# A change to a kernel

A Trainium2 kernel in raw Bass for eight cores. Each change is traced through the code before it is run; then its result is given, and at the end why.

## The inputs

From the reference program:

~~~python
kernel_name = 'mk_decoder_postln_d2_seqx_r8_d0ede3'
~~~

The reference program's inputs, by name, type and shape, before any split over the cores:

~~~text
x: float32 [16, 64, 512]
ctx_4096: float32 [16, 64, 512]
L0_attn_weight_qkv: float32 [6144, 512]
L0_attn_weight_proj: float32 [512, 4096]
L0_xattn_Wq: float32 [512, 512]
L0_xattn_bq: float32 [512]
L0_xattn_Wk: float32 [512, 512]
L0_xattn_bk: float32 [512]
L0_xattn_Wv: float32 [512, 512]
L0_xattn_bv: float32 [512]
L0_xattn_interference: float32 [16, 4, 4]
L0_xattn_amp: float32 [1]
L0_xattn_Wo: float32 [512, 512]
L0_xattn_bo: float32 [512]
L0_ffn_W_base: float32 [512, 512]
L0_ffn_b_base: float32 [512]
L0_ffn_W_router: float32 [8, 512]
L0_ffn_b_router: float32 [8]
L0_ffn_lora_A: float32 [8, 512, 16]
L0_ffn_lora_B: float32 [8, 16, 512]
L1_attn_Wq: float32 [4096, 512]
L1_attn_Wk: float32 [1024, 512]
L1_attn_Wv: float32 [1024, 512]
L1_attn_Wo: float32 [512, 4096]
L1_xattn_Wq: float32 [512, 512]
L1_xattn_bq: float32 [512]
L1_xattn_Wk: float32 [512, 128]
L1_xattn_bk: float32 [128]
L1_xattn_Wv: float32 [512, 128]
L1_xattn_bv: float32 [128]
L1_xattn_Wo: float32 [512, 512]
L1_xattn_bo: float32 [512]
L1_ffn_router_w: float32 [512, 16]
L1_ffn_router_b: float32 [16]
L1_ffn_router_bias: float32 [16]
L1_ffn_ew1: float32 [16, 512, 128]
L1_ffn_eb1: float32 [16, 128]
L1_ffn_ew2: float32 [16, 512, 128]
L1_ffn_eb2: float32 [16, 128]
L1_ffn_ew3: float32 [16, 128, 512]
L1_ffn_eb3: float32 [16, 512]
L1_ffn_sw1: float32 [512, 256]
L1_ffn_sb1: float32 [256]
L1_ffn_sw2: float32 [512, 256]
L1_ffn_sb2: float32 [256]
L1_ffn_sw3: float32 [256, 512]
L1_ffn_sb3: float32 [512]
~~~

## The kernel

This version passes the check below. Parts that the changes do not touch are left out, as marked.

~~~python
from contextlib import ExitStack
import numpy as np
import concourse.bass as bass
from concourse import mybir
F32 = mybir.dt.float32
F32R = mybir.dt.float32r
ALU = mybir.AluOpType
ACT = mybir.ActivationFunctionType
AX = mybir.AxisListType
CORES = 8
P = 128
SEQ_A, SEQ_B, DM = 16, 64, 512
BATCHES = SEQ_A // CORES
KC = DM // P
GROUPS, QPG, HD = 8, 4, 128
HEADS = GROUPS * QPG
SB = SEQ_B
KEYS = SEQ_A * SEQ_B
PAIR_KEYS = 2 * SEQ_A
PAIRS = SEQ_B // 2
QUARTERS = 4
QUARTER_PAIRS = PAIRS // QUARTERS
# ... lines 23 to 25 left out
BLOCK = 1024
# ... lines 27 to 30 left out
def wait(engine, semaphore, value):
    if value > 0:
        engine.wait_ge(semaphore, value)
# ... lines 34 to 37 left out
def bcast(ap, dim, n):
    shape = list(ap.shape)
    shape.insert(dim, n)
    return ap.unsqueeze(dim).broadcast_to(shape)
class WeightStream:
# ... lines 43 to 52 left out
    def block(self, width, used_by, split=False):
# ... lines 54 to 72 left out
    def high(self, act, n):
        m, w = self.split_at[n], self.widths[n]
        self.arrived(act, n)
        if m >= SPLIT_SLOTS:
            act.wait_ge(*self.used_by[self.split[m - SPLIT_SLOTS]])
        self.nc.scalar.copy(self.w_hi[:, m % SPLIT_SLOTS, 0:w], self.raw[:, n % RAW_SLOTS, 0:w]).then_inc(self.hi_done, 1)
    def low(self, dve, n):
        m, w = self.split_at[n], self.widths[n]
        dve.wait_ge(self.hi_done, m + 1)
        dve.tensor_tensor(self.w_lo[:, m % SPLIT_SLOTS, 0:w], self.raw[:, n % RAW_SLOTS, 0:w],
                          self.w_hi[:, m % SPLIT_SLOTS, 0:w].bitcast(F32), ALU.subtract).then_inc(self.lo_done, 1)
# ... lines 84 to 91 left out
    def columns(self, n, start, stop):
        return self.raw[:, n % RAW_SLOTS, start:stop]
class Core:
    def __init__(self, nc, ctx, d):
        self.nc, self.d = nc, d
        sb = lambda name, shape, dt=F32: ctx.enter_context(nc.sbuf_tensor(name, shape, dt))
        self.stream = WeightStream(nc, ctx, d["weights"])
        self.x = sb("x", [P, DM])
        self.xT = sb("xT", [P, KC, P])
        self.ident = sb("ident", [P, P])
        self.ctx_raw = sb("ctx_raw", [P, KC, P])
        self.bank = ctx.enter_context(nc.psum_tensor("banks", [P, 8, 512], F32))
        self.sem = lambda name: nc.alloc_semaphore(name=name)
        self.norm_semaphores = [self.sem("norm_" + name) for name in Norm.NAMES]
        self.cross_semaphores = [self.sem("cross_" + name) for name in CrossAttention.NAMES]
        self.still = sb("still", [P, P])
        self.still_set = self.sem("still_set")
        self.eps = sb("eps", [P, 1])
# ... lines 110 to 112 left out
    def project(self, pe, out, blocks, n, start=True, stop=True, source=None, chunks=range(KC), norm=None):
        x = self.xT if source is None else source
        per_block = KC // len(blocks)
        for k in chunks:
# ... lines 117 to 120 left out
            col = k % per_block * n
# ... lines 122 to 124 left out
    def busy(self, pe, b, n):
        for _ in range(n):
            pe.matmul(self.bank[:, b, 0:P], self.still[:], self.still[:], start=True, stop=True, skip_group_check=True)
    def residual(self, pe, out, start):
        return pe.matmul(out, self.ident[:], self.x[:], start=start, stop=False, skip_group_check=True)
class Norm:
    CHAIN = 6
    NAMES = ("step", "dev_done", "normed", "turned", "x_front_done", "x_back_done")
    def __init__(self, core, ctx, name, i, out_bank, turn_banks, out_done):
# ... lines 134 to 140 stand in the diff
        self.rows_done, self.rows_turned = [(a, KC * (i + 1)) for a in (self.normed, self.turned)]
    def rows(self, dve):
        nc, x = self.nc, self.core.x
        dve.wait_ge(*self.out_done)
        nc.vector.bn_stats(self.stats[:], self.out).then_inc(self.step, 1)
# ... lines 146 to 154 left out
        dve.wait_ge(self.step, self.CHAIN * self.i + 5)
        nc.vector.scalar_tensor_tensor(out=self.rstd[:], in0=self.newton[:], scalar=1.5, in1=self.rstd[:],
                                       op0=ALU.add, op1=ALU.mult).then_inc(self.step, 1)
        dve.wait_ge(self.step, self.CHAIN * self.i + 6)
        for k in range(KC):
# ... lines 160 to 165 stand in the diff
        if after is not None:
            self.nc.scalar.activation(self.unused[:], self.mv[:, 1:2], after)
# ... lines 168 to 187 left out
    def __init__(self, core, ctx, name, widths, rows={}):
# ... lines 189 to 201 left out
class ColumnAttention:
    def __init__(self, core, ctx):
        self.core, self.nc = core, core.nc
        sb = lambda name, shape, dt=F32, where=ctx: where.enter_context(core.nc.sbuf_tensor(f"l0a_{name}", shape, dt))
# ... lines 206 to 208 left out
        self.prob = sb("prob", [P, QUARTERS, QUARTER_PAIRS, PAIR_KEYS])
        self.top, self.total, self.inv = [sb(n, [P, QUARTERS, QUARTER_PAIRS]) for n in ("top", "total", "inv")]
        self.oT_hi, self.oT_lo = [sb(n, [P, 2, QPG, P], F32R) for n in ("oT_hi", "oT_lo")]
        self.probT = sb("probT", [P, JS, P])
# ... lines 213 to 226 left out
        block = core.stream.block
        self.wq, self.wk = {}, {}
# ... lines 229 to 234 left out
        self.wv, self.wo = [], {}
# ... lines 236 to 241 left out
        self.last = (self.out_done, 2 * GROUPS)
    def sync(self, sp):
        core, d = self.core, self.core.d
# ... lines 245 to 257 left out
        core, bank, stream = self.core, self.core.bank, self.core.stream
# ... lines 259 to 278 left out
        def scores(q, j):
            wait(pe, self.masked, q - 1)
            for c in range(KC):
                for i in range(4):
                    pair = QUARTER_PAIRS * q + 4 * j + i
                    mm = pe.matmul(bank[i * PAIR_KEYS:(i + 1) * PAIR_KEYS, q % 2, j * P:(j + 1) * P],
                                   self.xkT[:, c, pair * PAIR_KEYS:(pair + 1) * PAIR_KEYS],
                                   self.qk[:, c, 4 * pair:4 * pair + 4, :].rearrange("p t h -> p (t h)"),
                                   start=c == 0, stop=c == KC - 1, skip_group_check=True, tile_position=(0, i * PAIR_KEYS))
            if j == 1:
                mm.then_inc(self.scores_done, 1)
# ... lines 290 to 297 left out
        def turn_probs(q):
            pe.wait_ge(self.prob_ready, q + 1)
            for j in range(2):
                mm = pe.transpose(bank[:, self.prob_bank(q), j * P:(j + 1) * P],
                                  self.prob[:, q, 4 * j:4 * j + 4, :].rearrange("p a b -> p (a b)"), core.ident[:])
            mm.then_inc(self.prob_turned, 1)
# ... lines 304 to 334 left out
        def output(g):
            pe.wait_ge(self.o_lo_done, g + 1)
            for h in range(QPG):
                if h % 2 == 0:
                    stream.ready(pe, self.wo[g][h // 2])
                w_hi, w_lo = stream.halves(self.wo[g][h // 2], h % 2 * DM, (h % 2 + 1) * DM)
                mm = three_pass(pe, bank[:, 2, :], self.oT_hi[:, g % 2, h, :], self.oT_lo[:, g % 2, h, :], w_hi, w_lo,
                                False, g == GROUPS - 1 and h == QPG - 1)
                if h % 2 == 1:
                    mm.then_inc(self.out_done, 1)
# ... lines 345 to 391 left out
        blocks = [n for pair in self.wo.values() for n in pair]
        return blocks[2:3] if g == 0 else blocks[2 * g + 1:2 * g + 3]
    def scalar(self, act):
        nc, bank, stream = self.nc, self.core.bank, self.core.stream
# ... lines 396 to 409 left out
        def exponent(q):
            act.wait_ge(self.shifted, q + 1)
            nc.scalar.activation(self.prob[:, q], self.prob[:, q], ACT.Exp, scale=float(HD) ** -0.5).then_inc(self.exp_done, 1)
# ... lines 413 to 438 left out
        nc, bank, stream = self.nc, self.core.bank, self.core.stream
# ... lines 440 to 453 left out
    def vector_softmax(self, dve):
        nc, bank = self.nc, self.core.bank
# ... lines 456 to 460 left out
        def shift(q):
            scores = bank[:, 2 + q % 2, 0:2 * P].rearrange("p (a b) -> p a b", b=PAIR_KEYS)
            dve.wait_ge(self.scores_turned, q + 1)
            nc.vector.tensor_reduce(self.top[:, q], scores, AX.X, ALU.max).then_inc(self.top_done, 1)
            dve.wait_ge(self.top_done, q + 1)
            nc.vector.tensor_tensor(self.prob[:, q], scores, bcast(self.top[:, q], 2, PAIR_KEYS), ALU.subtract).then_inc(self.shifted, 1)
# ... lines 467 to 487 left out
        nc, stream = self.nc, self.core.stream
# ... lines 489 to 496 left out
    def gpsimd(self, pool):
        nc = self.nc
        nc.gpsimd.memset(self.core.eps[:], EPS).then_inc(self.core.eps_set, 1)
        for q in range(QUARTERS):
            pool.wait_ge(self.inv_done, q + 1)
            nc.gpsimd.tensor_tensor(self.prob[:, q], self.prob[:, q], bcast(self.inv[:, q], 2, PAIR_KEYS), ALU.mult).then_inc(self.prob_ready, 1)
# ... lines 503 to 513 stand in the diff
            self.D = 1
        self.scale = float(8 if mixed else 16) ** -0.5
        sb = lambda n, shape, dt=F32: ctx.enter_context(core.nc.sbuf_tensor(f"{name}_{n}", shape, dt))
        self.NV = DM if mixed else P
        self.v_rows = sb("v_rows", [P, P])
        self.KT, self.VT, self.QT = [sb(n, [P, KC, P]) for n in ("KT", "VT", "QT")]
        self.Kmask = sb("Kmask", [P, KC, 4, P])
# ... lines 521 to 527 stand in the diff
        self.biases = small["biases"][:].rearrange("p (i c) -> p i c", i=3)
        if mixed:
            self.inter, self.amp, self.same = small["inter"][:].rearrange("p (c j) -> p c j", c=KC), small["amp"], small["same"]
        else:
# ... lines 532 to 540 stand in the diff
            self.wq = [block(BLOCK, (self.q_done, 1)) for _ in range(2)]
            self.wv = [block(BLOCK, (self.v_done, 1)) for _ in range(2)]
# ... lines 543 to 545 left out
        self.wo = [block(BLOCK, (self.out_done, self.once)) for _ in range(2)]
        self.last = (self.out_done, self.once)
# ... lines 548 to 560 stand in the diff
            if k % 2 == 0:
# ... lines 562 to 574 stand in the diff
            mm = self.project_turned(pe, 6, self.wv, core.ctx_raw, chunks, features)
        else:
            mm = core.project(pe, bank[:, 1, 0:self.NV], self.wv, self.NV, source=core.ctx_raw, chunks=chunks)
        if chunks[-1] == KC - 1:
            mm.then_inc(self.v_done, 1)
    def mix_keys(self, pe):
        bank = self.core.bank
# ... lines 582 to 586 left out
    def mix_values(self, pe):
        bank = self.core.bank
        pe.wait_ge(self.vT_done, self.once)
        for c in range(KC):
            mm = pe.matmul(bank[:, 6, c * P:(c + 1) * P], self.VT[:, c, :], self.mix[:, c, :], start=True, stop=True, skip_group_check=True)
        mm.then_inc(self.v_mixed, 1)
# ... lines 593 to 604 stand in the diff
                for b in range(2):
                    mm = pe.matmul(bank[b * SB:(b + 1) * SB, 2 * (w % 2) + i, 0:4 * SB],
# ... lines 607 to 630 stand in the diff
            if c is None:
                return
            pe.wait_ge(self.o_done, (self.once - 1) * KC + c + 1)
# ... lines 634 to 643 stand in the diff
                pe.wait_ge(self.qT_done, h + 1)
# ... lines 645 to 651 left out
        pe.wait_ge(self.k_ready, self.once)
        scores(0)
        scores(1)
        if self.mixed:
            self.project_values(pe, (1, 2))
# ... lines 657 to 670 stand in the diff
            pe.wait_ge(self.x_biased, 2)
            core.residual(pe, bank[:, 7, :], True)
            scores(2)
            core.busy(pe, 5, 5)
# ... lines 675 to 687 stand in the diff
        act.wait_ge(*self.small.loaded)
        if self.mixed:
            act.wait_ge(self.k_mixed, self.once)
# ... lines 691 to 714 left out
    def scalar(self, act):
        nc, core, bank = self.nc, self.core, self.core.bank
        if self.mixed:
# ... lines 718 to 753 stand in the diff
        dve.wait_ge(self.k_done, self.once)
        self.add_bias(self.KT, 0, 0, range(KC)).then_inc(self.kT_done, 1)
        if not self.mixed:
            dve.wait_ge(self.v_done, self.once)
            nc.vector.tensor_tensor(self.v_rows[:], bank[:, 1, 0:P], self.v_bias[:], ALU.add).then_inc(self.v_read, 1)
    def build_mix(self, dve):
        nc, core = self.nc, self.core
        dve.wait_ge(*self.small.loaded)
        if self.mixed:
            nc.vector.tensor_scalar(self.inter, self.inter, self.amp[:, 0:1], 0.1, ALU.mult, ALU.mult).then_inc(self.mix_step, 1)
            dve.wait_ge(self.mix_step, 1)
            for c in range(KC):
# ... lines 766 to 768 left out
                nc.vector.tensor_tensor(self.mix[:, c, :], self.mix[:, c, :], core.ident[:], ALU.add).then_inc(self.mix_step, 1)
    def add_bias(self, to, b, i, chunks):
        chunks = slice(chunks[0], chunks[-1] + 1)
        return self.nc.vector.tensor_tensor(to[:, chunks], self.core.bank[:, b, :].rearrange("p (c n) -> p c n", c=KC)[:, chunks],
# ... lines 773 to 804 stand in the diff
        nc.gpsimd.memset(self.Vmask[:], 0.0).then_inc(self.zeroed, 1)
# ... lines 806 to 815 stand in the diff
        sb = lambda n, shape, dt=F32: ctx.enter_context(core.nc.sbuf_tensor(f"{name}_{n}", shape, dt))
        sem = lambda n: core.sem(f"{name}_{n}")
        self.base_bias, self.router_bias, self.inv_k = small["base_bias"], small["router_bias"], small["inv_k"]
        self.z, self.top, self.run, self.weight = [sb(n, [P, E0]) for n in ("z", "top", "run", "weight")]
# ... lines 820 to 824 left out
        block = core.stream.block
# ... lines 826 to 828 left out
        self.last = (self.out_done, 1)
    def tensor(self, pe, norm):
        core, bank, stream = self.core, self.core.bank, self.core.stream
# ... lines 832 to 839 left out
        pe.matmul(bank[:, 7, :], self.hwT[:], stream.columns(self.w_up, 0, DM), start=False, stop=True,
                  skip_group_check=True).then_inc(self.out_done, 1)
    def scalar(self, act):
        nc, bank = self.nc, self.core.bank
# ... lines 844 to 846 left out
        nc, bank = self.nc, self.core.bank
# ... lines 848 to 864 left out
        nc, core = self.nc, self.core
# ... lines 866 to 868 left out
class RowAttention:
    NQK = (QPG + 1) * P
    def __init__(self, core, ctx, before, small):
        self.core, self.nc, self.before, self.small = core, core.nc, before, small
        sb = lambda name, shape, dt=F32: ctx.enter_context(core.nc.sbuf_tensor(f"l1a_{name}", shape, dt))
# ... lines 874 to 878 left out
        self.prob = sb("prob", [P, 2, QPG, SB])
        self.top, self.total, self.inv = [sb(n, [P, 2, QPG]) for n in ("top", "total", "inv")]
        self.probT = sb("probT", [P, 2, 2, P])
# ... lines 882 to 887 left out
        block = core.stream.block
        self.wq, self.wkv, self.wo = {}, {}, {}
# ... lines 890 to 895 left out
        self.last = (self.out_done, 2 * GROUPS)
# ... lines 897 to 899 left out
    def tensor(self, pe, cross, norm):
        core, bank, stream = self.core, self.core.bank, self.core.stream
        def project(g):
# ... lines 903 to 906 left out
            for k in range(KC):
# ... lines 908 to 911 left out
                for h in range(QPG):
                    col = k % 2 * DM + h * HD
# ... lines 914 to 918 left out
            for k in range(KC):
                col = k * 2 * HD
# ... lines 921 to 925 left out
        def scores(g):
            pe.wait_ge(self.rope_done, g + 1)
            wait(pe, self.shifted, g)
            pe.matmul(bank[:, 4, 0:QPG * SB].rearrange("p (h n) -> p h n", h=QPG), self.ident_r[:], bcast(self.mask_r[:], 1, QPG),
                      start=True, stop=False, skip_group_check=True)
            for h in range(QPG):
                for b in range(2):
                    mm = pe.matmul(bank[b * SB:(b + 1) * SB, 4, h * SB:(h + 1) * SB],
                                   self.qkT[:, g % 2, h * P + b * SB:h * P + (b + 1) * SB],
                                   self.qkT[:, g % 2, QPG * P + b * SB:QPG * P + (b + 1) * SB],
                                   start=False, stop=h == QPG - 1, skip_group_check=True)
            mm.then_inc(self.scores_done, 1)
        def turn_probs(g):
            pe.wait_ge(self.prob_ready, g + 1)
            wait(pe, self.probT_done, g)
            for j in range(2):
                mm = pe.transpose(bank[:, 5, j * P:(j + 1) * P], self.prob[:, g % 2, 2 * j:2 * j + 2, :].rearrange("p a b -> p (a b)"),
                                  core.ident[:])
            mm.then_inc(self.prob_turned, 1)
        def attend(g):
# ... lines 946 to 956 left out
        def output(g, halves=range(2)):
            pe.wait_ge(self.o_lo_done, g + 1)
            for half in halves:
                stream.ready(pe, self.wo[g][half])
                for h in (2 * half, 2 * half + 1):
                    w_hi, w_lo = stream.halves(self.wo[g][half], h % 2 * DM, (h % 2 + 1) * DM)
                    mm = three_pass(pe, bank[:, 7, :], self.oT_hi[:, g % 2, h, :], self.oT_lo[:, g % 2, h, :], w_hi, w_lo,
                                    False, g == GROUPS - 1 and h == QPG - 1)
                mm.then_inc(self.out_done, 1)
# ... lines 966 to 992 stand in the diff
            act.wait_ge(self.rope_read, g + 1)
            wait(act, self.av_done, 2 * (g - 2))
# ... lines 995 to 998 left out
        def read_attended(g):
            act.wait_ge(self.av_done, 2 * (g + 1))
            wait(act, self.out_done, 2 * (g - 1))
            nc.scalar.copy(*self.attended(self.oT_hi, g)).then_inc(self.o_hi_done, 1)
        act.wait_ge(*self.small.loaded)
        nc.scalar.copy(self.mask_r[:], self.small["mask"][:])
# ... lines 1005 to 1022 stand in the diff
    def vector(self, dve, cross):
        nc, bank, stream = self.nc, self.core.bank, self.core.stream
# ... lines 1025 to 1033 left out
        def low_attended(g):
            dve.wait_ge(self.o_hi_done, g + 1)
            to, src = self.attended(self.oT_lo, g)
            nc.vector.tensor_tensor(to, src, self.attended(self.oT_hi, g)[0].bitcast(F32), ALU.subtract).then_inc(self.o_lo_done, 1)
        dve.wait_ge(*self.small.loaded)
# ... lines 1039 to 1045 stand in the diff
            nc.vector.tensor_reduce(self.top[:, g % 2], scores, AX.X, ALU.max).then_inc(self.top_done, 1)
            dve.wait_ge(self.top_done, g + 1)
            wait(dve, self.prob_turned, g - 1)
            nc.vector.tensor_tensor(self.prob[:, g % 2], scores, bcast(self.top[:, g % 2], 2, SB), ALU.subtract).then_inc(self.shifted, 1)
            dve.wait_ge(self.exp_done, g + 1)
            nc.vector.tensor_reduce(self.total[:, g % 2], self.prob[:, g % 2], AX.X, ALU.add).then_inc(self.total_done, 1)
# ... lines 1052 to 1057 stand in the diff
                rope(g + 2)
        low_attended(GROUPS - 1)
# ... lines 1060 to 1073 left out
class RoutedExperts:
    STEPS = 1 + E1 // QUAD
    def __init__(self, core, ctx, name, before, small):
        self.core, self.nc, self.before, self.small = core, core.nc, before, small
        sb = lambda n, shape, dt=F32: ctx.enter_context(core.nc.sbuf_tensor(f"{name}_{n}", shape, dt))
# ... lines 1079 to 1091 left out
        block = core.stream.block
        self.wr = [block(KC * P, (self.r_done, 1))]
        self.w12, self.w3 = {}, {}
# ... lines 1095 to 1099 left out
        self.last = (self.y_done, self.STEPS)
        self.GATE_STEPS = 22
    def columns(self, s):
        return (slice(0, 2 * P), 2 * P) if s == 0 else (slice(2 * P + (s - 1) * DM, 2 * P + s * DM), DM)
    def tensor(self, pe, norm):
        core, bank, stream = self.core, self.core.bank, self.core.stream
# ... lines 1106 to 1119 left out
        def output(s):
            pe.wait_ge(self.hT_lo_done, s + 1)
            n = self.columns(s)[1] // P
            for e in range(n):
                if e % 2 == 0:
                    stream.ready(pe, self.w3[s][e // 2])
                hT = [a[:, s % 2, e * P:(e + 1) * P] for a in (self.hT_hi, self.hT_lo)]
                mm = three_pass(pe, bank[:, 7, :], *hT, *stream.halves(self.w3[s][e // 2], e % 2 * DM, (e % 2 + 1) * DM),
                                False, s == self.STEPS - 1 and e == n - 1)
            mm.then_inc(self.y_done, 1)
# ... lines 1130 to 1148 left out
        nc, bank, stream = self.nc, self.core.bank, self.core.stream
# ... lines 1150 to 1163 left out
    def vector(self, dve):
        nc, bank = self.nc, self.core.bank
# ... lines 1166 to 1178 left out
        def biased(s):
            col, n = self.columns(s)
            h1, h2 = (bank[:, 0, 0:n], bank[:, 0, n:2 * n]) if s == 0 else (bank[:, s % 2, :], bank[:, 2 + s % 2, :])
            dve.wait_ge(self.h_done, 2 * s + 2)
            wait(dve, self.hid_done, s - 1)
            nc.vector.tensor_tensor(self.a1[:, s % 2, 0:n], h1, self.b1[:, col], ALU.add).then_inc(self.a1_done, 1)
            nc.vector.tensor_tensor(self.a2[:, s % 2, 0:n], h2, self.b2[:, col], ALU.add).then_inc(self.a2_done, 1)
        def product(s):
# ... lines 1187 to 1193 left out
            for e in range(QUAD):
                h, expert = slice(e * P, (e + 1) * P), QUAD * (s - 1) + e
                ins = nc.vector.scalar_tensor_tensor(out=self.hid[:, s % 2, h], in0=self.a1[:, s % 2, h],
# ... lines 1197 to 1206 stand in the diff
        grouped = lambda a: a[:].rearrange("p (g i) -> p g i", g=G1)
        dve.wait_ge(*self.small.loaded)
# ... lines 1209 to 1224 left out
        biased(0)
        product(0)
# ... lines 1227 to 1236 stand in the diff
        pool.wait_ge(*self.small.loaded)
        pool.wait_ge(*norm_before.rows_turned)
        nc.gpsimd.tensor_tensor(core.x[:], core.x[:], self.sb3[:], ALU.add).then_inc(self.x_biased, 1)
def build(nc, d, out):
    with ExitStack() as ctx:
        core = Core(nc, ctx, d)
        cross_widths = {"biases": 3 * KC, "row_mask": 4, "bo": DM}
        small_x0 = Constants(core, ctx, "x0", {**cross_widths, "inter": KC * 4, "amp": 1, "same": 32})
        mix = ctx.enter_context(nc.sbuf_tensor("x0_mix", [P, KC, P], F32))
# ... lines 1246 to 1253 left out
        with ExitStack() as c1:
            cross0 = CrossAttention(core, c1, "x0", True, attn0.last, small_x0, mix)
# ... lines 1256 to 1263 left out
        norm_a1 = Norm(core, ctx, "norm_a1", 3, 7, (3, 5, 6, 0), attn1.last)
# ... lines 1265 to 1269 left out
        stream = core.stream
        with nc.Block() as block:
# ... lines 1272 to 1285 left out
                sp.dma_start(out, core.x[:]).then_inc(stored, 16)
                sp.wait_ge(stored, 16)
# ... lines 1288 to 1295 stand in the diff
                ffn0.tensor(pe, norm_x0)
# ... lines 1297 to 1306 left out
            def _(act):
# ... lines 1308 to 1313 left out
                ffn0.scalar(act)
# ... lines 1315 to 1320 stand in the diff
                for b in range(2):
# ... lines 1322 to 1367 left out
def out_blocks(w, g):
    heads = [w[:, (QPG * g + h) * HD:(QPG * g + h + 1) * HD].T for h in range(QPG)]
    return [side(heads[0], heads[1]), side(heads[2], heads[3])]
def _weight_blocks(n):
    blocks = []
# ... lines 1373 to 1386 left out
    blocks = []
# ... lines 1388 to 1390 left out
    low, router = n[f + "lora_A"].transpose(1, 0, 2).reshape(DM, P), np.repeat(n[f + "W_router"].T, R0, axis=1)
# ... lines 1392 to 1424 left out
    inv = 1.0 / 500000.0 ** (np.arange(0, HD, 2, dtype=np.float32) / HD)
    wavelen = 2.0 * np.pi / inv
    low, high = 1024 / 1.0, 1024 / 4.0
# ... lines 1428 to 1493 left out
~~~

## The check

Each version is built for the chip and then run in the instruction-level simulator with its race detector on. The run must end, and the outputs must be finite and agree with the reference within bounds. A version can fail by a data race, a semaphore race, a deadlock, NaN or inf, wrong values, a read of memory that it has not written, or a refusal by the build. The simulator fills memory that was never written with NaN and refuses most reads of bytes that still belong to an earlier tile.

## Change 1, to the kernel above

~~~diff
--- before.py
+++ after.py
@@ -134,7 +134,7 @@
         self.core, self.nc, self.i = core, core.nc, i
         sb = lambda n, shape: ctx.enter_context(core.nc.sbuf_tensor(f"{name}_{n}", shape, F32))
         self.stats, self.mv = sb("stats", [P, 6]), sb("mv", [P, 2])
-        self.neg_half, self.dev, self.rstd, self.newton, self.unused = [sb(n, [P, 1]) for n in ("neg_half", "dev", "rstd", "newton", "unused")]
+        self.neg_half, self.dev, self.rstd, self.newton, self.unused, self.idle = [sb(n, [P, 1]) for n in ("neg_half", "dev", "rstd", "newton", "unused", "idle")]
         self.step, self.dev_done, self.normed, self.turned, self.x_front_done, self.x_back_done = core.norm_semaphores
         self.out, self.turn_banks = core.bank[:, out_bank, :], [core.bank[:, b, 0:P] for b in turn_banks]
         self.out_done = out_done
@@ -160,6 +160,8 @@
             part = slice(k * P, (k + 1) * P)
             nc.vector.tensor_scalar(x[:, part], self.out[:, part], self.mv[:, 0:1], self.rstd[:, 0:1],
                                     ALU.subtract, ALU.mult).then_inc(self.normed, 1)
+    def prepare(self, act):
+        self.nc.scalar.activation(self.idle[:], self.core.eps[:], ACT.Sqrt)
     def root(self, act, after=None):
         act.wait_ge(self.step, self.CHAIN * self.i + 2)
         self.nc.scalar.activation(self.dev[:], self.mv[:, 1:2], ACT.Sqrt, bias=self.core.eps[:]).then_inc(self.dev_done, 1)
@@ -503,11 +505,11 @@
 class CrossAttention:
     NAMES = ("mix_step", "k_done", "v_done", "q_done", "v_read", "kT_done", "vT_done", "qT_done", "k_mixed", "v_mixed", "q_mixed", "k_ready",
              "q_front_ready", "q_back_ready", "zeroed", "v_masked", "scores_done", "top_done", "shifted", "exp_done", "total_done",
-             "inv_done", "prob_ready", "prob_turned", "probT_ready", "av_done", "o_done", "out_done",
-             "x_biased")
+             "inv_done", "prob_ready", "last_ready", "prob_turned", "probT_ready", "av_done", "o_done", "out_done",
+             "x_biased", "q_begun")
     def __init__(self, core, ctx, name, mixed, before, small, mix=None):
         self.core, self.nc, self.mixed, self.before, self.small, self.mix = core, core.nc, mixed, before, small, mix
-        self.unit_rows, self.q_bank = (32, 1) if mixed else (64, 2)
+        self.unit_rows, self.q_banks = (32, (1, 1, 3, 3)) if mixed else (64, (2, 4, 4, 4))
         self.places = 0 if mixed else 4
         self.W, self.U, self.D = DM // self.unit_rows // 2, P // self.unit_rows, 8 if mixed else 16
         if mixed:
@@ -521,7 +523,7 @@
         self.Qmix = sb("Qmix", [P, KC, P]) if mixed else None
         self.Vmask = sb("Vmask", [P, 2, 2 * DM + 5 * self.D])
         self.prob = sb("prob", [P, 4, 8, SB])
-        self.probT = sb("probT", [P, 2, 4, P])
+        self.probT = sb("probT", [P, 3, 4, P])
         self.top, self.total, self.inv = [sb(n, [P, 4, 8]) for n in ("top", "total", "inv")]
         self.oT = sb("oT", [P, KC, P])
         self.row_mask, self.bo = small["row_mask"], small["bo"]
@@ -532,9 +534,9 @@
             self.v_bias = small["v_bias"]
         (self.mix_step, self.k_done, self.v_done, self.q_done, self.v_read, self.kT_done, self.vT_done, self.qT_done, self.k_mixed, self.v_mixed,
          self.q_mixed, self.k_ready, self.q_front_ready, self.q_back_ready, self.zeroed, self.v_masked, self.scores_done, self.top_done, self.shifted,
-         self.exp_done, self.total_done, self.inv_done, self.prob_ready, self.prob_turned, self.probT_ready, self.av_done,
-         self.o_done, self.out_done, self.x_biased) = core.cross_semaphores
-        self.once, self.past = (1, 0) if mixed else (2, DM // 32 // 2)
+         self.exp_done, self.total_done, self.inv_done, self.prob_ready, self.last_ready, self.prob_turned, self.probT_ready, self.av_done,
+         self.o_done, self.out_done, self.x_biased, self.q_begun) = core.cross_semaphores
+        self.once, self.past, self.steps_past = (1, 0, 0) if mixed else (2, DM // 32 // 2, DM // 32 // 2 + 1)
         block = core.stream.block
         self.wk = [block(BLOCK, (self.k_done, self.once)) for _ in range(2)]
         if mixed:
@@ -548,13 +550,21 @@
     def unit(self, w, i):
         c, u = divmod(2 * w + i, self.U)
         return slice(u * self.unit_rows, (u + 1) * self.unit_rows), c
+    def step(self, s):
+        return (s, (0, 1)) if s < self.W - 1 else (self.W - 1, (s - self.W + 1,))
+    def heads(self, a, s):
+        w, units = self.step(s)
+        return a[:, w % 4, 4 * units[0]:4 * units[-1] + 4]
+    def turned(self, s):
+        return self.core.bank[:, 4 if s < self.W else 0, :]
     def completes(self, w):
         return w * 2 // self.U if w >= 0 and (w + 1) * 2 % self.U == 0 else None
     def read_scores(self, w):
         return self.core.bank[:, 2 * (w % 2):2 * (w % 2) + 2, 0:4 * SB].rearrange("p i (u k) -> p i u k", u=4)
     def attended(self, c):
         return self.core.bank[:, 6 - c % 2, 0:P]
-    def project_turned(self, pe, b, blocks, source, chunks=range(KC), features=range(KC), norm=None):
+    def project_turned(self, pe, b, blocks, source, chunks=range(KC), features=range(KC), norm=None, first=None):
+        banks = [b] * KC if isinstance(b, int) else b
         for k in chunks:
             if norm is not None:
                 norm.ready(pe, k)
@@ -562,13 +572,17 @@
                 self.core.stream.ready(pe, blocks[k // 2])
             for f in features:
                 col = k % 2 * DM + f * P
-                mm = pe.matmul(self.core.bank[:, b, f * P:(f + 1) * P], self.core.stream.columns(blocks[k // 2], col, col + P),
-                               source[:, k, :], start=k == 0 and f == 0, stop=k == KC - 1, skip_group_check=True)
+                mm = pe.matmul(self.core.bank[:, banks[f], f * P:(f + 1) * P], self.core.stream.columns(blocks[k // 2], col, col + P),
+                               source[:, k, :], start=k == 0 and (f == 0 or banks[f] != banks[f - 1]), stop=k == KC - 1, skip_group_check=True)
+                if k == KC - 1 and f == first:
+                    mm.then_inc(self.q_begun, 1)
         return mm
-    def project_keys(self, pe):
+    def project_keys(self, pe, chunks=range(KC)):
         core = self.core
         pe.wait_ge(core.ctx_loaded, 16)
-        self.project_turned(pe, 0, self.wk, core.ctx_raw).then_inc(self.k_done, 1)
+        mm = self.project_turned(pe, 0, self.wk, core.ctx_raw, chunks)
+        if chunks[-1] == KC - 1:
+            mm.then_inc(self.k_done, 1)
     def project_values(self, pe, chunks=range(KC), features=range(KC)):
         core, bank = self.core, self.core.bank
         if self.mixed:
@@ -593,12 +607,11 @@
     def tensor(self, pe, norm):
         core, bank = self.core, self.core.bank
         queries = self.Qmix if self.mixed else self.QT
-        pP = bank[:, 4, :]
         def scores(w):
-            wait(pe, self.shifted, self.past + w - 1)
+            wait(pe, self.shifted, self.steps_past + w - 1)
             if self.mixed and w in (0, 4):
                 pe.wait_ge(self.q_back_ready if w else self.q_front_ready, 1)
-            if not self.mixed and w < 2:
+            if not self.mixed and w < 3:
                 pe.wait_ge(self.qT_done, w + 3)
             for i in range(2):
                 r, c = self.unit(w, i)
@@ -607,24 +620,30 @@
                                    queries[r, c, b * SB:(b + 1) * SB], self.Kmask[r, c, :, b * SB:(b + 1) * SB],
                                    start=True, stop=True, skip_group_check=True, tile_position=(r.start, b * SB))
             mm.then_inc(self.scores_done, 1)
-        def turn_probs(w):
-            pe.wait_ge(self.prob_ready, self.past + w + 1)
-            wait(pe, self.probT_ready, self.past + w)
-            for i in range(4):
+        def turn_probs(s):
+            w, units = self.step(s)
+            if s < self.W:
+                pe.wait_ge(self.prob_ready, self.past + s + 1)
+            else:
+                pe.wait_ge(self.last_ready, self.once)
+            wait(pe, self.probT_ready, self.steps_past + w)
+            pP = self.turned(s)
+            for i in range(2 * units[0], 2 * units[-1] + 2):
                 mm = pe.transpose(pP[:, i * P:(i + 1) * P], self.prob[:, w % 4, 2 * i:2 * i + 2, :].rearrange("p a b -> p (a b)"), core.ident[:])
             mm.then_inc(self.prob_turned, 1)
-        def attend(w):
-            pe.wait_ge(self.probT_ready, self.past + w + 1)
-            if w == 0:
+        def attend(s):
+            w, units = self.step(s)
+            pe.wait_ge(self.probT_ready, self.steps_past + s + 1)
+            if s == 0:
                 pe.wait_ge(self.v_masked, 2 * self.once)
             for b in range(2):
                 for pair in range(2):
-                    for i in range(2):
+                    for i in units:
                         r, c = self.unit(w, i)
                         wait(pe, self.o_done, (self.once - 1) * KC + c - 1)
                         col = pair * DM + c * P
                         mm = pe.matmul(self.attended(c)[r, b * SB:(b + 1) * SB], self.Vmask[:, b, col + r.start:col + r.stop],
-                                       self.probT[:, w % 2, 2 * i + pair, b * SB:(b + 1) * SB],
+                                       self.probT[:, w % 3, 2 * i + pair, b * SB:(b + 1) * SB],
                                        start=pair == 0, stop=pair == 1, skip_group_check=True, tile_position=(0, r.start))
             mm.then_inc(self.av_done, 1)
         def output(c):
@@ -634,10 +653,10 @@
             mm = core.project(pe, bank[:, 7, :], self.wo, DM, start=False, source=self.oT, chunks=(c,))
             if c == KC - 1:
                 mm.then_inc(self.out_done, 1)
-        self.project_turned(pe, self.q_bank, self.wq, core.xT, (0, 1), norm=norm)
+        self.project_turned(pe, self.q_banks, self.wq, core.xT, (0, 1), norm=norm)
         if self.mixed:
             self.mix_keys(pe)
-        self.project_turned(pe, self.q_bank, self.wq, core.xT, (2, 3), norm=norm).then_inc(self.q_done, 1)
+        self.project_turned(pe, self.q_banks, self.wq, core.xT, (2, 3), norm=norm, first=1 if self.mixed else 0).then_inc(self.q_done, 1)
         if self.mixed:
             self.project_values(pe, (0,), (0, 1))
             for h in range(2):
@@ -657,14 +676,17 @@
             scores(2)
             self.project_values(pe, (3,))
             scores(3)
+            turn_probs(0)
             self.mix_values(pe)
-            turn_probs(0)
             pe.wait_ge(self.x_biased, 1)
             core.residual(pe, bank[:, 7, :], True)
             scores(4)
             turn_probs(1)
+            core.busy(pe, 5, 1)
             scores(5)
+            core.busy(pe, 5, 1)
             turn_probs(2)
+            core.busy(pe, 5, 2)
             attend(0)
             attend(1)
         else:
@@ -675,13 +697,19 @@
             scores(3)
             turn_probs(0)
             core.busy(pe, 5, 2)
-        for w in range(3 if self.mixed else 1, self.W):
-            attend(w - 1)
+        last = self.W - 1
+        for w in range(3 if self.mixed else 1, last):
             if w + 3 < self.W:
                 scores(w + 3)
+            attend(w - 1)
             turn_probs(w)
             output(0 if self.mixed and w == 3 else self.completes(w - 1))
-        attend(self.W - 1)
+        turn_probs(last)
+        turn_probs(last + 1)
+        attend(last - 1)
+        attend(last)
+        attend(last + 1)
+        output(self.completes(last - 1))
         output(KC - 1)
     def scalar_keys(self, act):
         nc, bank, stream = self.nc, self.core.bank, self.core.stream
@@ -718,36 +746,47 @@
             self.scalar_keys(act)
             act.wait_ge(self.q_mixed, 2)
             nc.scalar.copy(self.Qmix[:, 2:4, :].rearrange("p c n -> p (c n)"), bank[:, 5, 0:2 * P]).then_inc(self.q_back_ready, 1)
-        def read_probT(w):
-            act.wait_ge(self.prob_turned, self.past + w + 1)
-            wait(act, self.av_done, self.past + w - 1)
-            nc.scalar.copy(self.probT[:, w % 2].rearrange("p i n -> p (i n)"), bank[:, 4, :]).then_inc(self.probT_ready, 1)
-        def exponent(w):
-            act.wait_ge(self.shifted, self.past + w + 1)
-            nc.scalar.activation(self.prob[:, w % 4], self.prob[:, w % 4], ACT.Exp, scale=self.scale).then_inc(self.exp_done, 1)
-        def read_attended(w):
-            c = self.completes(w)
-            if c is not None:
-                act.wait_ge(self.av_done, self.past + w + 1)
+        def read_probT(s):
+            w, units = self.step(s)
+            turned = slice(2 * units[0], 2 * units[-1] + 2)
+            act.wait_ge(self.prob_turned, self.steps_past + s + 1)
+            wait(act, self.av_done, self.steps_past + w - 2)
+            nc.scalar.copy(self.probT[:, w % 3, turned], self.turned(s).rearrange("p (i n) -> p i n", i=4)[:, turned]).then_inc(self.probT_ready, 1)
+        def exponent(s):
+            act.wait_ge(self.shifted, self.steps_past + s + 1)
+            nc.scalar.activation(self.heads(self.prob, s), self.heads(self.prob, s), ACT.Exp, scale=self.scale).then_inc(self.exp_done, 1)
+        def read_attended(s):
+            c = self.completes(self.step(s)[0])
+            if s >= 0 and c is not None:
+                act.wait_ge(self.av_done, self.steps_past + s + 1)
                 nc.scalar.copy(self.oT[:, c, :], self.attended(c)).then_inc(self.o_done, 1)
+        last = self.W - 1
         exponent(0)
+        exponent(1)
         if self.mixed:
             act.wait_ge(self.v_done, 1)
             for c in range(KC):
                 ins = nc.scalar.activation(self.VT[:, c, :], bank[:, 6, c * P:(c + 1) * P], ACT.Identity, bias=self.biases[:, 1, c:c + 1])
             ins.then_inc(self.vT_done, 1)
-        exponent(1)
-        for w in range(self.W):
+        for w in range(last):
+            sooner = self.mixed and w in (1, 2)
             if not (self.mixed and w == 2):
                 read_attended(w - 1)
+            if sooner:
+                exponent(w + 2)
             read_probT(w)
             if self.mixed and w == 2:
                 read_attended(1)
-            if w + 2 < self.W:
+            if w + 2 <= last and not sooner:
                 exponent(w + 2)
+            if w + 2 == last:
+                exponent(last + 1)
             if self.mixed and w < 2:
                 self.scalar_values(act, w)
-        read_attended(self.W - 1)
+        read_probT(last)
+        read_probT(last + 1)
+        read_attended(last - 1)
+        read_attended(last + 1)
     def vector_context(self, dve):
         nc, bank = self.nc, self.core.bank
         dve.wait_ge(*self.small.loaded)
@@ -773,32 +812,46 @@
                                             bcast(self.biases[:, i, chunks], 2, P), ALU.add)
     def vector(self, dve):
         nc, core, bank = self.nc, self.core, self.core.bank
+        dve.wait_ge(self.q_begun, self.once)
+        self.add_bias(self.QT, self.q_banks[0], 2, (0, 1) if self.mixed else (0,)).then_inc(self.qT_done, 1)
         dve.wait_ge(self.q_done, self.once)
-        self.add_bias(self.QT, self.q_bank, 2, (0, 1)).then_inc(self.qT_done, 1)
-        self.add_bias(self.QT, self.q_bank, 2, (2, 3)).then_inc(self.qT_done, 1)
+        if not self.mixed:
+            self.add_bias(self.QT, self.q_banks[1], 2, (1,)).then_inc(self.qT_done, 1)
+        self.add_bias(self.QT, self.q_banks[3], 2, (2, 3)).then_inc(self.qT_done, 1)
         if self.mixed:
             dve.wait_ge(self.q_mixed, 1)
             nc.vector.tensor_copy(self.Qmix[:, 0:2, :].rearrange("p c n -> p (c n)"), bank[:, 4, 0:2 * P]).then_inc(self.q_front_ready, 1)
-        def soften(ahead, behind):
-            if ahead is not None:
-                scores = self.read_scores(ahead)
-                top = self.top[:, ahead % 4].rearrange("p (i u) -> p i u", i=2)
-                prob = self.prob[:, ahead % 4].rearrange("p (i u) k -> p i u k", i=2)
-                dve.wait_ge(self.scores_done, self.past + ahead + 1)
-                nc.vector.tensor_reduce(top, scores, AX.X, ALU.max).then_inc(self.top_done, 1)
-            if behind is not None:
-                dve.wait_ge(self.exp_done, self.past + behind + 1)
-                nc.vector.tensor_reduce(self.total[:, behind % 4], self.prob[:, behind % 4], AX.X, ALU.add).then_inc(self.total_done, 1)
-            if behind is not None:
-                dve.wait_ge(self.total_done, self.past + behind + 1)
-                wait(dve, self.prob_ready, self.past + behind - 3)
-                nc.vector.reciprocal(self.inv[:, behind % 4], self.total[:, behind % 4]).then_inc(self.inv_done, 1)
-            if ahead is not None:
-                dve.wait_ge(self.top_done, self.past + ahead + 1)
-                wait(dve, self.prob_turned, self.past + ahead - 3)
-                nc.vector.tensor_tensor(prob, scores, bcast(top, 3, SB), ALU.subtract).then_inc(self.shifted, 1)
-        for w in range(self.W + 1):
-            soften(w if w < self.W else None, w - 1 if w > 0 else None)
+        def find_top(w):
+            top = self.top[:, w % 4].rearrange("p (i u) -> p i u", i=2)
+            dve.wait_ge(self.scores_done, self.past + w + 1)
+            nc.vector.tensor_reduce(top, self.read_scores(w), AX.X, ALU.max).then_inc(self.top_done, 1)
+        def shift(s):
+            w, units = self.step(s)
+            i = slice(units[0], units[-1] + 1)
+            top = self.top[:, w % 4].rearrange("p (i u) -> p i u", i=2)[:, i]
+            prob = self.prob[:, w % 4].rearrange("p (i u) k -> p i u k", i=2)[:, i]
+            dve.wait_ge(self.top_done, self.past + w + 1)
+            wait(dve, self.prob_turned, self.steps_past + w - 3)
+            nc.vector.tensor_tensor(prob, self.read_scores(w)[:, i], bcast(top, 3, SB), ALU.subtract).then_inc(self.shifted, 1)
+        def take_total(s):
+            w = self.step(s)[0]
+            dve.wait_ge(self.exp_done, self.steps_past + s + 1)
+            nc.vector.tensor_reduce(self.heads(self.total, s), self.heads(self.prob, s), AX.X, ALU.add).then_inc(self.total_done, 1)
+            dve.wait_ge(self.total_done, self.steps_past + s + 1)
+            wait(dve, self.prob_ready, self.past + w - 3)
+            nc.vector.reciprocal(self.heads(self.inv, s), self.heads(self.total, s)).then_inc(self.inv_done, 1)
+        last = self.W - 1
+        for w in range(self.W):
+            find_top(w)
+            if w > 0:
+                take_total(w - 1)
+            shift(w)
+        shift(last + 1)
+        take_total(last)
+        take_total(last + 1)
+        dve.wait_ge(self.inv_done, self.steps_past + last + 2)
+        prob, inv = self.heads(self.prob, last + 1), self.heads(self.inv, last + 1)
+        nc.vector.tensor_tensor(prob, prob, bcast(inv, 2, SB), ALU.mult).then_inc(self.last_ready, 1)
     def gpsimd(self, pool, norm_before):
         nc, core, stream = self.nc, self.core, self.core.stream
         pool.wait_ge(*self.before)
@@ -806,10 +859,10 @@
         pool.wait_ge(*self.small.loaded)
         pool.wait_ge(*norm_before.rows_turned)
         nc.gpsimd.tensor_tensor(core.x[:], core.x[:], self.bo[:], ALU.add).then_inc(self.x_biased, 1)
-        for w in range(self.W):
-            pool.wait_ge(self.inv_done, self.past + w + 1)
-            nc.gpsimd.tensor_tensor(self.prob[:, w % 4], self.prob[:, w % 4], bcast(self.inv[:, w % 4], 2, SB),
-                                    ALU.mult).then_inc(self.prob_ready, 1)
+        for s in range(self.W):
+            prob, inv = self.heads(self.prob, s), self.heads(self.inv, s)
+            pool.wait_ge(self.inv_done, self.steps_past + s + 1)
+            nc.gpsimd.tensor_tensor(prob, prob, bcast(inv, 2, SB), ALU.mult).then_inc(self.prob_ready, 1)
 class LowRankExperts:
     def __init__(self, core, ctx, name, before, small):
         self.core, self.nc, self.before, self.small = core, core.nc, before, small
@@ -966,27 +1019,30 @@
         project(0)
         project(1)
         pe.wait_ge(self.mask_rounded, 1)
-        for g in range(GROUPS):
+        last = GROUPS - 1
+        for g in range(last):
             scores(g)
             if g + 2 < GROUPS:
                 project(g + 2)
-            elif g + 2 == GROUPS:
+            else:
                 pe.wait_ge(self.rope_read, GROUPS)
                 pe.wait_ge(self.v_done, GROUPS)
                 cross.project_keys(pe)
+                scores(last)
             if g == 0:
                 core.residual(pe, bank[:, 7, :], True)
             else:
                 output(g - 1, [0])
-            if g == GROUPS - 1:
-                output(g - 1, [1])
-                cross.project_values(pe)
             turn_probs(g)
-            if 1 <= g < GROUPS - 1:
+            if g > 0:
                 output(g - 1, [1])
             attend(g)
-        core.busy(pe, 6, 5)
-        output(GROUPS - 1)
+        cross.project_values(pe)
+        turn_probs(last)
+        output(last - 1, [0])
+        attend(last)
+        output(last - 1, [1])
+        output(last)
     def scalar(self, act, cross):
         nc, bank, stream = self.nc, self.core.bank, self.core.stream
         def read_v(g):
@@ -1005,18 +1061,29 @@
         nc.scalar.copy(self.ident_r[:], self.core.ident[:]).then_inc(self.mask_rounded, 1)
         read_v(0)
         read_v(1)
-        for g in range(GROUPS):
-            if g > 0:
-                read_attended(g - 1)
+        def exponent(g):
             act.wait_ge(self.shifted, g + 1)
             nc.scalar.activation(self.prob[:, g % 2], self.prob[:, g % 2], ACT.Exp, scale=float(HD) ** -0.5).then_inc(self.exp_done, 1)
-            for n in self.wo[g]:
-                stream.high(act, n)
+        def read_probT(g):
             act.wait_ge(self.prob_turned, g + 1)
             wait(act, self.av_done, 2 * (g - 1))
             nc.scalar.copy(self.probT[:, g % 2].rearrange("p j n -> p (j n)"), bank[:, 5, 0:2 * P]).then_inc(self.probT_done, 1)
+        last = GROUPS - 1
+        for g in range(last):
+            if g > 0:
+                read_attended(g - 1)
+            exponent(g)
+            for n in self.wo[g]:
+                stream.high(act, n)
+            if g == last - 1:
+                exponent(last)
+            read_probT(g)
             if g + 2 < GROUPS:
                 read_v(g + 2)
+        read_attended(last - 1)
+        stream.high(act, self.wo[last][0])
+        read_probT(last)
+        stream.high(act, self.wo[last][1])
         read_attended(GROUPS - 1)
     def attended(self, oT, g):
         return oT[:, g % 2].rearrange("p (j o) n -> p o j n", o=2), self.core.bank[:, 2:4, 0:2 * P].rearrange("p o (j n) -> p o j n", j=2)
@@ -1039,7 +1106,7 @@
         rope(0)
         rope(1)
         for g in range(GROUPS):
-            if g > 0:
+            if 0 < g < GROUPS - 1:
                 low_attended(g - 1)
             scores = bank[:, 4, 0:QPG * SB].rearrange("p (h n) -> p h n", h=QPG)
             dve.wait_ge(self.scores_done, g + 1)
@@ -1052,6 +1119,8 @@
             dve.wait_ge(self.total_done, g + 1)
             wait(dve, self.prob_ready, g - 1)
             nc.vector.reciprocal(self.inv[:, g % 2], self.total[:, g % 2]).then_inc(self.inv_done, 1)
+            if g == GROUPS - 1:
+                low_attended(g - 1)
             for n in self.wo[g]:
                 stream.low(dve, n)
             if g + 2 < GROUPS:
@@ -1197,10 +1266,11 @@
                                                      scalar=self.gate[:, expert:expert + 1], in1=self.a2[:, s % 2, h],
                                                      op0=ALU.mult, op1=ALU.mult)
             ins.then_inc(self.hid_done, 1)
+        def low_weights(s):
+            for block in self.w3[s]:
+                self.core.stream.low(dve, block)
         def low_hidden(s):
             n = self.columns(s)[1]
-            for block in self.w3[s]:
-                self.core.stream.low(dve, block)
             dve.wait_ge(self.hT_hi_done, s + 1)
             nc.vector.tensor_tensor(self.hT_lo[:, s % 2, 0:n], bank[:, 4 + s % 2, 0:n], self.hT_hi[:, s % 2, 0:n].bitcast(F32),
                                     ALU.subtract).then_inc(self.hT_lo_done, 1)
@@ -1227,10 +1297,16 @@
         ranks(self.masked[:], E1, self.rank[:])
         link(nc.vector.scalar_tensor_tensor(out=self.gate[:], in0=self.rank[:], scalar=1.5, in1=self.score[:],
                                             op0=ALU.is_lt, op1=ALU.mult))
+        low_weights(0)
         low_hidden(0)
+        last = self.STEPS - 1
         for s in range(1, self.STEPS):
-            biased(s)
+            if s < last:
+                biased(s)
             product(s)
+            low_weights(s)
+            if s + 1 == last:
+                biased(last)
             low_hidden(s)
     def gpsimd(self, pool, norm_before):
         nc, core = self.nc, self.core
@@ -1288,8 +1364,9 @@
             @block.tensor
             def _(pe):
                 attn0.tensor(pe)
-                cross0.project_keys(pe)
+                cross0.project_keys(pe, (0, 1, 2))
                 norm_a0.turn(pe, (0, 1))
+                cross0.project_keys(pe, (3,))
                 cross0.tensor(pe, norm_a0)
                 core.busy(pe, 0, 9)
                 norm_x0.turn(pe, (0, 1))
@@ -1315,6 +1392,7 @@
                 norm_f0.root(act, ACT.Exp)
                 norm_f0.front(act)
                 attn1.scalar(act, cross1)
+                norm_a1.prepare(act)
                 cross1.scalar_keys(act)
                 norm_a1.root(act, ACT.Exp)
                 norm_a1.front(act)
~~~

### Trace

1. The hunks in order.
- `Norm`: new `idle` [P,1] and `prepare`, an extra Sqrt.
- `CrossAttention`: `last_ready`, `q_begun`, `steps_past` and `q_banks` are new; `probT` goes from 2 to 3 slots; the last window is split into two steps; `project_turned` spans two banks; `project_keys` takes chunks.
- PE: `turn_probs`, `attend` and the main loop are reordered, and `busy(pe, 5, …)` calls are added.
- ACT, DVE and Pool loops follow the steps, and DVE multiplies the last half.
- `RowAttention`: `scores(last)` comes earlier, `project_values` moves, and the tail is reordered on PE, ACT and DVE.
- `RoutedExperts`: `low_weights` is split out and `biased(last)` comes earlier.
- `build`: the x0 keys are split around `norm_a0.turn`, and `prepare` is called.

2. Step counts. Mixed: `unit_rows` 32, U=4, W=8; steps 0..6 are whole, 7 is (7,(0,)) and 8 is (7,(1,)). Unmixed: U=2, W=4, steps 0..4. After the mixed block `shifted`, `exp_done`, `total_done`, `inv_done`, `prob_turned`, `probT_ready` and `av_done` hold 9 = `steps_past`. `scores_done`, `top_done` and `prob_ready` hold 8 = `past`, since Pool runs `range(self.W)`. `last_ready` and `q_begun` reach 1, then 2 = `once`. Each wait uses the matching base.

3. Query banks. Does the second bank get its own start? `start=k == 0 and (f == 0 or banks[f] != banks[f - 1])` fires at f=0 and f=2 for (1,1,3,3), and at f=0 and f=1 for (2,4,4,4). The Trainium skill's PSUM page says `first_mm` clears a whole bank's bits, and later columns with clear bits overwrite, so the sums are right. `first=1` or `first=0` marks the last matmul into the first bank, so DVE reads a bank that PE has left.

4. Bank reuse by scores. Mixed `scores(1)` writes banks 2 and 3, while DVE reads query features 2,3 from bank 3. PE passes `pe.wait_ge(self.qT_done, h + 1)` for h=0,1 before `scores(0)`, so both bias reads are complete. Unmixed `scores(w)` waits for 3, 4, 5; window w uses chunk w, and `scores(3)` inherits 5. Bank 4 is then read before `turn_probs(0)`. This closes. The banks of `norm_a0.turn` and of `mix_keys` are left out, so a clash with bank 3 cannot be tested.

5. Mixed PE start. `turn_probs(0)` now precedes `mix_values`. It needs `prob_ready` 1, hence exp(0); ACT issues `exponent(0)` and `exponent(1)` before its `v_done` wait, and `scores(0)`, `scores(1)` are already issued. `vT_done` follows `project_values(pe, (3,))`, also earlier on PE. No cycle. The new busy matmuls write bank 5 after `scores(4)`, which waits for `q_back_ready`, the completion of ACT's bank 5 copy. `attend(2)` is the first attend into bank 5 and comes later on PE.

6. Middle trips, mixed. ACT at w=2 issues `exponent(4)` before `read_probT(2)`. It needs `shifted` 5: `shift(4)` needs `scores(4)`, `prob_turned` 1 and exp(3), which ACT issued at w=1. PE at w=3: `scores(6)` needs `shifted` 5; `attend(2)` needs `probT_ready` 3; `output(0)` needs `read_attended(1)`, which waits for `av_done` 2. At w=4 `scores(7)` needs `shifted` 6, where exp(4) feeds `take_total(4)`. Each is reachable.

7. The three probT slots. `read_probT(w)` overwrites w-3, so w-2 attends must be complete: `wait(act, self.av_done, self.steps_past + w - 2)`. For w=7 this is 5, and `attend(4)` precedes `turn_probs(7)` on PE. Bank 4: `turn_probs(7)` waits for `probT_ready` 7. For step 8, w is 7 and the bank is 0, so step 7's copy need not be awaited.

8. Is bank 0 free for step 8? Its last scores are `scores(6)`, read by `shift(6)` on DVE; `last_ready` comes from a later DVE instruction, and VectorE is strict FIFO in the PSUM page. In the unmixed block it is `scores(2)`, read by `shift(2)`. The following `core.busy(pe, 0, 9)` comes after `attend(8)`, which waits for `probT_ready` 9. Closed by that wait.

9. The split half. Pool multiplies heads 0..3 of slot 3, DVE heads 4..7; the bytes are disjoint. DVE waits for `inv_done` 9 before its multiply. PE step 7 reads heads 0..3 after `prob_ready` 8; step 8 reads 2i for i=2,3, heads 4..7, after `last_ready`.

10. Tail, unmixed. PE: turn 3, turn 4, attend 2, 3, 4. `attend(3)`, c=3, waits for `o_done` 4+2=6, supplied by `read_attended(1)` at ACT w=2, before ACT's tail. `read_attended(2)` waits for `av_done` 12 and `read_attended(4)` for 14. Bank 6 is read while PE writes bank 5, so no bank is shared. For mixed, `completes(6)` is None and both calls return.

11. Row attention. `scores(7)` at g=6 needs `rope_done` 8 (`rope(7)` at DVE g=5) and `shifted` 7. DVE reaches `shift(7)` after `low` of wo[6], whose highs ACT issued before `exponent(7)`. `shift(7)` needs `prob_turned` 6, already met. `read_probT(6)` follows `exponent(7)`, which has no need of PE past `scores(7)`.

12. The rest of that tail. `low_attended(6)` on DVE follows the reciprocal; it needs `read_attended(6)`, `av_done` 14, and `attend(6)` precedes `project_values`. `turn_probs(7)` needs only Pool's product. `output(6,[0])` needs `o_lo_done` 7. ACT's `high(wo[7][0])` would, even with two split slots, await only `output(6,[0])`, and that does not need `read_probT(7)`; `high(wo[7][1])` follows `read_probT(7)`. `out_done` order is still 5, 6, 7.

13. Could `project_values` before `output(6)` starve the weight ring? If the order is wo6, wo7, wk, wv, the span wo6a..wv is seven blocks. The earlier kernel's keys already needed wo5a..wk1, eight. The creation order is left out.

14. Experts. `biased(last)` waits for `h_done` 2·last+2 and `hid_done` last-1, the latter met by `product`. It precedes `low_hidden(last-1)`, so PE must compute the last hidden inputs before `output(last-1)`; that loop is left out. It is also called only if STEPS is at least 3; E1 is left out, though grouped routing suggests that.

15. Split x0 keys. Chunk 3 keeps block 1, already made ready at k=2, and `start` is only at k=0. `k_done` now follows the turn; whether DVE waits for `k_done` before `norm_a0.rows` is in left-out lines. Nothing printed gives a cycle. `prepare` reads `core.eps`, used by earlier roots on the same engine, and writes its own `idle`.

16. Forecast: the printed counts all close. The riskiest new access is the bank 0 transpose of the second half, ordered by `pe.wait_ge(self.last_ready, self.once)`. What remains is left-out order: the creation of the weight blocks, PE in the experts, DVE around the x0 keys, and the users of bank 3. A pass is expected.

Verdict before the run: it passes the check (chance of passing: 77 in 100).

### Result

The version passed the check.

## Why change 1 passed

A near version failed with a data race:

~~~text
PsumBankConflict: PSUM bank conflict (core 0): DVE READ(banks) and the earlier PE WRITE(banks) both use PSUM bank 1, partitions 0-31, and nothing orders them: the earlier instruction is PE instruction #684 and engine DVE is only synchronized with PE instructions through #682.
Prior Instruction I-1188 :  PE Matmult out=[dt.float32@banks_set+896:[[4096, 128], [1, 128]]] in=[dt.float32@xT_set+384:[[512, 128], [1, 128]], dt.float32@w_raw_set+3968:[[11264, 128], [1, 128]]] start_tensor_calc=False stop_tensor_calc=True tile_size=(128, 128) tile_position=(0, 0)  update:S[cross_q_done]++1
[cut]
~~~

From that version to this one (the hunks that bear on the fault; 6 others are left out):

~~~diff
--- before.py
+++ after.py
@@ -510,5 +510,5 @@
     def __init__(self, core, ctx, name, mixed, before, small, mix=None):
         self.core, self.nc, self.mixed, self.before, self.small, self.mix = core, core.nc, mixed, before, small, mix
-        self.unit_rows, self.q_bank = (32, 1) if mixed else (64, 2)
+        self.unit_rows, self.q_banks = (32, (1, 1, 3, 3)) if mixed else (64, (2, 4, 4, 4))
         self.places = 0 if mixed else 4
         self.W, self.U, self.D = DM // self.unit_rows // 2, P // self.unit_rows, 8 if mixed else 16
@@ -563,4 +565,5 @@
         return self.core.bank[:, 6 - c % 2, 0:P]
     def project_turned(self, pe, b, blocks, source, chunks=range(KC), features=range(KC), norm=None, first=None):
+        banks = [b] * KC if isinstance(b, int) else b
         for k in chunks:
             if norm is not None:
@@ -570,6 +573,6 @@
             for f in features:
                 col = k % 2 * DM + f * P
-                mm = pe.matmul(self.core.bank[:, b, f * P:(f + 1) * P], self.core.stream.columns(blocks[k // 2], col, col + P),
-                               source[:, k, :], start=k == 0 and f == 0, stop=k == KC - 1, skip_group_check=True)
+                mm = pe.matmul(self.core.bank[:, banks[f], f * P:(f + 1) * P], self.core.stream.columns(blocks[k // 2], col, col + P),
+                               source[:, k, :], start=k == 0 and (f == 0 or banks[f] != banks[f - 1]), stop=k == KC - 1, skip_group_check=True)
                 if k == KC - 1 and f == first:
                     mm.then_inc(self.q_begun, 1)
@@ -626,4 +628,5 @@
                 pe.wait_ge(self.last_ready, self.once)
             wait(pe, self.probT_ready, self.steps_past + w)
+            pP = self.turned(s)
             for i in range(2 * units[0], 2 * units[-1] + 2):
                 mm = pe.transpose(pP[:, i * P:(i + 1) * P], self.prob[:, w % 4, 2 * i:2 * i + 2, :].rearrange("p a b -> p (a b)"), core.ident[:])
@@ -749,5 +752,5 @@
             act.wait_ge(self.prob_turned, self.steps_past + s + 1)
             wait(act, self.av_done, self.steps_past + w - 2)
-            nc.scalar.copy(self.probT[:, w % 3, turned], bank[:, 4, :].rearrange("p (i n) -> p i n", i=4)[:, turned]).then_inc(self.probT_ready, 1)
+            nc.scalar.copy(self.probT[:, w % 3, turned], self.turned(s).rearrange("p (i n) -> p i n", i=4)[:, turned]).then_inc(self.probT_ready, 1)
         def exponent(s):
             act.wait_ge(self.shifted, self.steps_past + s + 1)
~~~

The change lets DVE begin on the query projection early: `q_begun` is raised inside the last chunk's loop, at `if k == KC - 1 and f == first:`, while PE still has later features to write. That is sound only if those features lie in another PSUM bank. The lines that make it so are `self.unit_rows, self.q_banks = (32, (1, 1, 3, 3)) if mixed else (64, (2, 4, 4, 4))` and `self.core.bank[:, banks[f], f * P:(f + 1) * P]`. Mixed, features 0 and 1 are in bank 1, and 2 and 3 in bank 3, read after `q_done`. Unmixed, only feature 0 is in bank 2. The added start term opens the second bank's own accumulation group.

The near version kept one `q_bank`. Its message shows DVE reading bank 1 while PE's matmul into columns 384 to 511 (`banks_set+896`, that is 512+384: bank 1, feature 3, the one that raises `cross_q_done`) is unordered. DVE is synchronized through #682, the writer is #684: two matmuls on, as feature 3 is from feature 1. The reader is likely the first `add_bias` after `q_begun`. The columns are disjoint; the rule, from the PSUM page and the message, is that two engines must be ordered per bank and quadrant.

On a chip. No chip run of this version is shown, and a pass in the simulator leaves that open.

The trace in hindsight. The forecast was right. Step 3 decided it: the marked matmul is the last into the first bank. Step 8 correctly closes the transpose in bank 0, which the near version did not have: its step 8 used bank 4. Step 16 ranks that transpose riskiest; the near run shows the early query read was at least as exposed. One step overstates: step 12 says that `turn_probs(7)` needs only Pool's product, but `wait(pe, self.probT_done, g)` also asks for `probT_done` 7. ACT's `read_probT(6)` raises that without needing anything later on PE, so the conclusion of the step stands.

Steps 4, 13, 14 and 15 left doubts on unprinted lines: users of bank 3, the weight ring's order, the experts' PE loop, DVE around the x0 keys. The pass settles these for the simulator only. Step 12's "even with two split slots" is a supposition, since the slot count is left out. Step 15 treats `idle` as harmless.

To carry over. When a semaphore is raised partway through a run of matmuls so that another engine can start reading, check that every later matmul of the run writes a different PSUM bank (or quadrant), not merely different columns, and that each bank used gets its own start.
